# A change to a kernel

A Trainium2 kernel in Tile for eight cores. Each change is traced through the code before it is run; then its result is given, and at the end why.

## The inputs

From the reference program:

~~~python
kernel_name = 'mk_sandwich_d1_jaxref_r8_9cdc19'
_drawn_inputs = setup_float32
def setup_float32(seed: int=0):
    np.random.seed(seed)
    _w = jnp.asarray
    def _L0_attn_setup():
        import jax, jax.numpy as jnp
        import numpy as np
        EPS = 1e-08
        def rms_norm(x, scale):
            d = x.shape[-1]
            norm = jnp.linalg.norm(x, ord=2, axis=-1, keepdims=True)
            rms = norm * d ** (-0.5)
            return scale * (x / (rms + EPS))
        key = jax.random.key(0)
        ks = jax.random.split(key, 4)
        B, N, C, H = (2, 256, 128, 16)
        hd = C // H
        x = jax.random.normal(ks[0], (B, N, C), dtype=jnp.float32)
        Wqkv = jax.random.normal(ks[1], (C, 3 * C), dtype=jnp.float32) * C ** (-0.5)
        Wproj = jax.random.normal(ks[2], (C, C), dtype=jnp.float32) * C ** (-0.5)
        bproj = jnp.zeros((C,), dtype=jnp.float32)
        q_scale = jnp.ones((hd,), dtype=jnp.float32)
        k_scale = jnp.ones((hd,), dtype=jnp.float32)
        return {'x': x, 'Wqkv': Wqkv, 'Wproj': Wproj, 'bproj': bproj, 'q_scale': q_scale, 'k_scale': k_scale}
    _L0_attn_in = _L0_attn_setup()
    def _L0_ffn_setup():
        import jax, jax.numpy as jnp
        import numpy as np
        E, K = (8, 2)
        DM, DE = (128, 352)
        B, S = (1, 256)
        EPS = 1e-06
        def _rmsnorm(x, w):
            var = jnp.mean(jnp.square(x), axis=-1, keepdims=True)
            return x * jax.lax.rsqrt(var + EPS) * w
        key = jax.random.key(0)
        kx, kg, k1, k2, k3 = jax.random.split(key, 5)
        def kaiming_uniform(k, shape, fan_in):
            bound = 1.0 / np.sqrt(fan_in)
            return jax.random.uniform(k, shape, jnp.float32, -bound, bound)
        return {'x': jax.random.normal(kx, (B, S, DM), jnp.float32), 'gate_w': kaiming_uniform(kg, (E, DM), DM), 'rms_w': jnp.ones((DM,), jnp.float32), 'W1': kaiming_uniform(k1, (E, DE, DM), DE * DM), 'W2': kaiming_uniform(k2, (E, DE, DM), DE * DM), 'W3': kaiming_uniform(k3, (E, DM, DE), DM * DE)}
    _L0_ffn_in = _L0_ffn_setup()
    _d = {'L0_attn_x': _L0_attn_in['x'], 'L0_attn_Wqkv': _L0_attn_in['Wqkv'], 'L0_attn_Wproj': _L0_attn_in['Wproj'], 'L0_attn_bproj': _L0_attn_in['bproj'], 'L0_attn_q_scale': _L0_attn_in['q_scale'], 'L0_attn_k_scale': _L0_attn_in['k_scale'], 'L0_ffn_gate_w': _L0_ffn_in['gate_w'], 'L0_ffn_rms_w': _L0_ffn_in['rms_w'], 'L0_ffn_W1': _L0_ffn_in['W1'], 'L0_ffn_W2': _L0_ffn_in['W2'], 'L0_ffn_W3': _L0_ffn_in['W3']}
    _x0 = _d['L0_attn_x']
    _d['L0_attn_x'] = jax.random.normal(jax.random.fold_in(jax.random.key(0), 1), (4, 512, 128), dtype=_x0.dtype)
    del _x0
    return _d
def setup_float32(seed=0):
    import zlib
    import numpy as np
    out = dict(_drawn_inputs(seed))
    spreads = {'L0_attn_bproj': (0.0, 0.1),
     'L0_attn_q_scale': (1.0, 0.2),
     'L0_attn_k_scale': (1.0, 0.2),
     'L0_ffn_rms_w': (1.0, 0.6)}
    factors = {'L0_ffn_gate_w': 47.621, 'L0_ffn_W1': 44.297, 'L0_ffn_W2': 43.579, 'L0_ffn_W3': 43.438}
    for name, (base, spread) in spreads.items():
        noise = np.random.default_rng([zlib.crc32(name.encode()), seed]).standard_normal(out[name].shape)
        drawn = base * np.exp(spread * noise) if base else spread * noise
        out[name] = jnp.asarray(drawn.astype(out[name].dtype))
    for name, factor in factors.items():
        out[name] = (out[name] * factor).astype(out[name].dtype)
    return out
def setup_inputs():
    return {k: jnp.asarray(v).astype(jnp.bfloat16) for k, v in setup_float32(0).items()}
~~~

## The kernel

This version passes the check below. Lines that stand in the diff are not repeated here, as marked.

~~~python
from contextlib import ExitStack
import concourse.bass as bass
import concourse.tile as tile
from concourse import mybir
from concourse.libnrt import ArmIdentity
from concourse.replica_groups import get_dma_mask_from_physical
F32 = mybir.dt.float32
BF = mybir.dt.bfloat16
I32 = mybir.dt.int32
ACT = mybir.ActivationFunctionType
OP = mybir.AluOpType
AX = mybir.AxisListType
ALL = [list(range(8))]
H, HD, C, DE, E = 16, 8, 128, 352, 8
WF = 1152
def input_shard_spec():
    r = ("core_a", "core_b", "hbm")
    return {
        "L0_attn_x": (("core_a", "core_b"), None, None),
        "L0_ffn_W1": (r, None, None),
        "L0_ffn_W2": (r, None, None),
        "L0_ffn_W3": (r, None, None),
    }
def _phys_of_rank(arm, r):
    want = arm.logical - arm.logical % 8 + r
    base = (int(arm) % 128) // 8 * 8
    for k in range(base, base + 8):
        a = ArmIdentity(k, n=128)
        if a.logical == want:
            return a.pa
    raise AssertionError("rank is not on this chip")
def kernel(tc, ins, outs):
    nc = tc.nc
    x_d = ins["L0_attn_x"]
    out_d = outs[0]
# ... lines 36 to 44 stand in the diff
        xa = sb.tile([128, 4, C], BF, name="xa")
        nc.sync.dma_start(out=xa[:].rearrange("p (g t) c -> p g (t c)", g=2), in_=x_d[0, :, :].rearrange("(g p t) c -> p g (t c)", g=2, t=2))
        wq = sb.tile([128, 384], BF, name="wq")
        nc.scalar.dma_start(out=wq[:], in_=ins["L0_attn_Wqkv"][:])
        nc.scalar.preload_act_table_set("natural_log_exp_and_others")
        half_pe = nc.tensor.partition_id() % 2
        ident = sb.tile([128, 128], BF, name="ident")
        nc.gpsimd.memset(ident[:], 0.0)
        nc.gpsimd.affine_select(out=ident[:], in_=ident[:], compare_op=OP.not_equal, fill=1.0, base=0, pattern=[[-1, 128]], channel_multiplier=1)
        blk = sb.tile([128, 16], BF, name="blk")
        nc.gpsimd.memset(blk[:], 1.0)
        nc.gpsimd.affine_select(out=blk[:], in_=blk[:], compare_op=OP.is_ge, fill=0.0, base=0, pattern=[[-8, 16]], channel_multiplier=1)
        nc.gpsimd.affine_select(out=blk[:], in_=blk[:], compare_op=OP.is_ge, fill=0.0, base=7, pattern=[[8, 16]], channel_multiplier=-1)
        mask = sb.tile([128, 16, 128], BF, name="mask")
        nc.gpsimd.tensor_copy(mask[:], blk[:].unsqueeze(2).to_broadcast([128, 16, 128]))
        kt_t = [sb.tile([128, 512], BF, name=f"kt{i}") for i in range(2)]
        nc.gpsimd.memset(kt_t[0][64:128, :], 1.0)
        nc.gpsimd.memset(kt_t[1][0:64, :], 1.0)
        va = sb.tile([128, 4, 16, 9], BF, name="va")
        nc.gpsimd.memset(va[:], 1.0)
        wn = sb.tile([128, 9, 128], BF, name="wn")
        nc.gpsimd.memset(wn[96:128, 2, :], 0.0)
        nc.gpsimd.memset(wn[96:128, 5, :], 0.0)
        nc.gpsimd.memset(wn[:, 8, 96:128], 0.0)
        big = sb.tile([128, 2, 8, 128], BF, name="big")
        nc.gpsimd.memset(big[:], 0.0)
        zeros = sb.tile([128, 512], BF, name="zeros")
        nc.vector.memset(zeros[:], 0.0)
        ones = sb.tile([128, 128], BF, name="ones")
        nc.vector.memset(ones[:], 1.0)
        tiny = sb.tile([128, 1], F32, name="tiny")
        nc.vector.memset(tiny[:], 1e-30)
        bias = sb.tile([128, 128], BF, name="bias")
        nc.vector.memset(bias[:], 0.0)
        half_v = nc.vector.partition_id() % 2
        cmat = sb.tile([128, 128], BF, name="cmat")
        nc.vector.tensor_scalar(out=cmat[:], in0=ident[:], scalar1=-1.0 / 128.0, scalar2=None, op0=OP.add)
        qks = sb.tile([128, 2], BF, name="qks")
        for i, n in ((0, "L0_attn_q_scale"), (1, "L0_attn_k_scale")):
            src = ins[n][:]
            nc.sync.dma_start(out=qks[:, i:i + 1], in_=bass.AP(src.tensor, src.offset, [[0, 16], [1, 8], [1, 1]]))
        for i, n in ((0, "L0_ffn_W1"), (3, "L0_ffn_W2")):
            w = ins[n]
            nc.sync.dma_start(out=wn[:, i:i + 2, :], in_=w[0, 0:256, :].rearrange("(k p) d -> p k d", p=128))
            nc.sync.dma_start(out=wn[0:96, i + 2, :], in_=w[0, 256:352, :])
        nc.sync.dma_start(out=wn[:, 6:9, :].rearrange("p k d -> p (k d)")[:, 0:352], in_=ins["L0_ffn_W3"][0, :, :])
        wp = sb.tile([128, 128], BF, name="wp")
        nc.sync.dma_start(out=wp[:], in_=ins["L0_attn_Wproj"][:])
        rms_w = sb.tile([128, 1], BF, name="rms_w")
        nc.sync.dma_start(out=rms_w[:], in_=ins["L0_ffn_rms_w"][:].rearrange("(p o) -> p o", o=1))
# ... lines 95 to 202 stand in the diff
                nc.tensor.matmul(s[:, j * 512:j * 512 + 512], lhsT=kt_t[lo][:, kt * 128:(kt + 1) * 128],
                                 rhs=qm[:, h0:h0 + 4, hf * 128:hf * 128 + 128], start=True, stop=True)
        def s_exp(u):
            pr = wk.tile([128, 8, 128], BF, tag="pr", name="pr")
            pr_t[u] = pr
            nc.scalar.activation(pr[:].rearrange("p h q -> p (h q)"), s_t[u][:], ACT.Exp)
# ... lines 209 to 215 stand in the diff
            for i in range(8):
                h = 8 * lo + i
                nc.tensor.matmul(o[:, h, :], lhsT=pr_t[u][:, i, :], rhs=va[:, kt, h, :], start=False, stop=(u % 8 == 7), skip_group_check=True)
        def newton(eng, u, tag):
            y = sb.tile([128, 1], F32, name="ny_" + tag)
            eng.tensor_scalar(out=y[:].bitcast(I32), in0=u.bitcast(I32), scalar1=-0.5, scalar2=float(0x5F3759DF), op0=OP.mult, op1=OP.add)
            hx = sb.tile([128, 1], F32, name="nh_" + tag)
            eng.tensor_scalar(out=hx[:], in0=u, scalar1=-0.5, scalar2=None, op0=OP.mult)
            for k in range(2):
                t = sb.tile([128, 1], F32, name=f"nt{k}_" + tag)
                if eng is nc.vector:
                    eng.scalar_tensor_tensor(out=t[:], in0=y[:], scalar=y[:], in1=hx[:], op0=OP.mult, op1=OP.mult)
                    eng.scalar_tensor_tensor(out=y[:], in0=t[:], scalar=1.5, in1=y[:], op0=OP.add, op1=OP.mult)
                else:
                    eng.tensor_tensor(out=t[:], in0=y[:], in1=y[:], op=OP.mult)
# ... lines 231 to 237 stand in the diff
            nc.vector.tensor_copy(xo[:], xa[:, bass.ds(half_v * 2, 2), :])
            mo = sb.tile([128, 2, 2], F32, name="mo")
            nc.vector.tensor_copy(mo[:], mv[:, bass.ds(half_v * 2, 2), :])
            vx = sb.tile([128, 2], F32, name="vx")
            nc.gpsimd.tensor_scalar(out=vx[:], in0=mo[:, :, 1], scalar1=NQ, scalar2=1e-11, op0=OP.mult, op1=OP.add)
            xc = sb.tile([128, 2, C], F32, name="xc")
            for t in range(2):
                nc.gpsimd.tensor_scalar(out=xc[:, t, :], in0=xo[:, t, :], scalar1=mo[:, t, 0:1], scalar2=None, op0=OP.subtract)
            G.update(mo=mo, vx=vx, xc=xc)
        def c_norm(hf):
            o = oacc[hf]
            rec = wk.tile([128, 16], F32, tag="rec", name="rec")
            nc.vector.reciprocal(rec[:], o[:, :, 8])
            at = wk.tile([128, 16, 8], BF, tag="at", name="at")
# ... lines 252 to 264 stand in the diff
        def c_stats(hf, fill=()):
            fill = list(fill)
            n = str(hf)
            pp, xc = G["pp", hf], G["xc"][:, hf, :]
            bs = sb.tile([128, 6], F32, name="bs" + n)
            nc.vector.bn_stats(out=bs[:], in_=pp[:])
            c2 = sb.tile([128, 1], F32, name="c2" + n)
            dmp = wk.tile([128, 128], F32, tag="dmp", name="dmp")
            nc.vector.tensor_tensor_reduce(out=dmp[:], in0=pp[:], in1=xc, scale=2.0 * NQ / 128.0, scalar=0.0, op0=OP.mult, op1=OP.add, accum_out=c2[:])
            m1 = sb.tile([128, 2], F32, name="m1" + n)
            nc.vector.bn_aggr(out=m1[:], in_=bs[:])
            u = sb.tile([128, 1], F32, name="u1" + n)
            nc.vector.tensor_scalar(out=u[:], in0=m1[:, 1:2], scalar1=1e-5, scalar2=None, op0=OP.add)
            vps = sb.tile([128, 1], F32, name="vps" + n)
            nc.vector.tensor_scalar(out=vps[:], in0=m1[:, 1:2], scalar1=NQ, scalar2=None, op0=OP.mult)
            if fill:
                fill.pop(0)()
            r1 = newton(nc.vector, u[:], "a" + n)
            a = sb.tile([128, 1], F32, name="a" + n)
            nc.vector.scalar_tensor_tensor(out=a[:], in0=vps[:], scalar=r1[:], in1=c2[:], op0=OP.mult, op1=OP.add)
            z = sb.tile([128, 128], F32, name="z" + n)
            v2 = sb.tile([128, 1], F32, name="v2" + n)
            nc.vector.scalar_tensor_tensor(out=z[:], in0=pp[:], scalar=r1[:], in1=xc, op0=OP.mult, op1=OP.add)
            nc.vector.scalar_tensor_tensor(out=v2[:], in0=a[:], scalar=r1[:], in1=G["vx"][:, hf:hf + 1], op0=OP.mult, op1=OP.add)
            nb = sb.tile([128, 1], F32, name="nb" + n)
            nc.vector.tensor_tensor(out=nb[:], in0=m1[:, 0:1], in1=r1[:], op=OP.mult)
            if fill:
                fill.pop(0)()
            sy = newton(nc.vector, v2[:], "b" + n)
            y = wk.tile([128, 128], BF, tag="y", name="y")
            nc.vector.tensor_scalar(out=y[:], in0=z[:], scalar1=nb[:], scalar2=sy[:], op0=OP.subtract, op1=OP.mult)
            while fill:
                fill.pop(0)()
            G["y", hf] = y
            uc = sb.tile([128, 1], F32, name="uc" + n)
            nc.gpsimd.tensor_scalar(out=uc[:], in0=v2[:], scalar1=1.0 / NQ, scalar2=1e-5, op0=OP.mult, op1=OP.add)
            r2 = newton(nc.gpsimd, uc[:], "c" + n)
            xf = sb.tile([128, 128], F32, name="xf" + n)
            nc.gpsimd.tensor_scalar(out=xf[:], in0=z[:], scalar1=nb[:], scalar2=r2[:], op0=OP.subtract, op1=OP.mult)
            x1 = sb.tile([128, 128], F32, name="x1" + n)
# ... lines 305 to 352 stand in the diff
            G["up", hf, p] = t
        def m_silu(hf, p):
            s = wk.tile([128, 8, 128], BF, tag="silu", name="silu")
# ... lines 356 to 362 stand in the diff
            G["gate", hf, g] = t
        def m_gcopy(hf, g):
            c = wk.tile([128, 4, 128], BF, tag="gcp", name="gcp", bufs=6)
            nc.scalar.copy(c[:], G["gate", hf, g][:])
            G["gate", hf, g] = c
        def m_hh(hf, g, eng=None):
            h = wk.tile([128, 4, 128], BF, tag="hh", name="hh", bufs=6)
            (eng or nc.vector).tensor_tensor(out=h[:], in0=G["silu", hf, g // 2][:, 4 * (g % 2):4 * (g % 2) + 4, :], in1=G["gate", hf, g][:], op=OP.mult)
# ... lines 371 to 377 stand in the diff
                nc.tensor.matmul(G["acc", hf][:], lhsT=G["hh", hf, g][:, i, :], rhs=wall[:, e, 768 + k * 128:768 + (k + 1) * 128], start=(c == 0), stop=(c == 23))
        def m_tail(hf):
            n = str(hf)
            f = sb.tile([128, 128], F32, name="f" + n)
            nc.vector.tensor_tensor(out=f[:], in0=G["acc", hf][:], in1=G["xf", hf][:], op=OP.add)
            u = sb.tile([128, 1], F32, name="u3" + n)
            dmp = wk.tile([128, 128], F32, tag="dmp", name="dmp")
            nc.vector.tensor_tensor_reduce(out=dmp[:], in0=f[:], in1=f[:], scale=1.0 / 128.0, scalar=1e-5, op0=OP.mult, op1=OP.add, accum_out=u[:])
            r3 = newton(nc.vector, u[:], "d" + n)
            fin = sb.tile([128, 128], BF, name="fin" + n)
            nc.vector.scalar_tensor_tensor(out=fin[:], in0=f[:], scalar=r3[:], in1=G["x1", hf][:], op0=OP.mult, op1=OP.add)
            return fin
        out_v = out_d.rearrange("b n c -> (b n) c").rearrange("(r p t) c -> t p r c", r=8, t=2)
        def gather(hf, fin):
            for arm in tc.SwitchCoreId([mybir.EngineType.Pool], n=128):
                rank = arm.logical % 8
                root = _phys_of_rank(arm, 0)
                if rank:
                    cc.remote_dma(big[:, hf, rank, :], fin[:], remote_sem=cc.sems[1 + hf], pid=root.pnc, routing_id=root.rid,
                                  dma_engine_mask=get_dma_mask_from_physical(arm.pa.phys, root.phys))
                else:
                    tot = sum(bin(get_dma_mask_from_physical(_phys_of_rank(arm, r).phys, root.phys)).count("1") for r in range(1, 8))
                    cc.wait_inc(cc.sems[1 + hf], tot, acquire=[big[:, hf, :, :]])
            nc.sync.dma_start(out=out_v[hf, :, 0, :], in_=fin[:])
            nc.sync.dma_start(out=out_v[hf, :, 1:8, :], in_=big[:, hf, 1:8, :])
        wmine = sb.tile([128, WF], BF, name="wmine")
# ... lines 404 to 410 stand in the diff
                    nc.tensor.transpose(d, wn[:, k, :], ident[:])
                else:
                    nc.tensor.matmul(d, lhsT=wn[:, k, :], rhs=cmat[:], start=True, stop=True)
            nc.vector.tensor_copy(wmine[:, a * 128:b * 128], pT[:, 0:(b - a) * 128])
        rmsf = sb.tile([128, 1], F32, name="rmsf")
# ... lines 416 to 422 stand in the diff
            for b in (2, 3):
                bcast_r(pbk[:, b * 128:(b + 1) * 128], b)
        def send_w():
            nonlocal cc
            cc = st.enter_context(tc.collective(replica_groups=ALL, shared_outs=[wall[:], big[:]], sems=3))
            inc = cc.remote_dma_broadcast_einops(wall[:], wmine[:], remote_sem=cc.sems[0], repeat="R p f -> S p R f")
# ... lines 429 to 444 stand in the diff
            7: [lambda: c_norm(0)],
            8: [lambda: c_tr(0)],
            9: [lambda: c_proj(0), lambda: c_stats(0)],
            13: [lambda: c_yT(0)],
            14: [lambda: c_router(0)],
        }
        for u in range(16):
            s_exp(u)
            if u + 2 < 16:
                s_mm(u + 2)
            pv_mm(u)
# ... lines 456 to 500 stand in the diff
        m_silu(1, 2)
        m_gate(1, 0)
# ... lines 503 to 521 stand in the diff
        f_a = m_tail(0)
        f_b = m_tail(1)
        man.__exit__(None, None, None)
        gather(0, f_a)
        gather(1, f_b)
~~~

## The check

Each version is built for the chip and then run in the instruction-level simulator with its race detector on. The run must end, and the outputs must be finite and agree with the reference within bounds. A version can fail by a data race, a semaphore race, a deadlock, NaN or inf, wrong values, a read of memory that it has not written, or a refusal by the build. The simulator fills memory that was never written with NaN and refuses most reads of bytes that still belong to an earlier tile. Tile gives a tile its slot at its first write; tiles of one tag take their slots in the order in which the code first writes them, while other ready work may be reordered; a deadlock over slots is found when the kernel is built.

## Change 1, to the kernel above

~~~diff
--- before.py
+++ after.py
@@ -36,9 +36,17 @@
     with ExitStack() as st:
         sb = st.enter_context(tc.tile_pool(name="sb", bufs=1))
         wk = st.enter_context(tc.tile_pool(name="wk", bufs=3))
-        ps_s = st.enter_context(tc.tile_pool(name="pss", bufs=2, space=bass.MemoryType.PSUM))
-        ps_acc = st.enter_context(tc.tile_pool(name="psa", bufs=2, space=bass.MemoryType.PSUM))
-        ps_mis = st.enter_context(tc.tile_pool(name="psm", bufs=2, space=bass.MemoryType.PSUM))
+        pool_ps = st.enter_context(tc.tile_pool(name="ps", bufs=1, space=bass.MemoryType.PSUM))
+        cnt = {"ps": 0, "m": 0, "s": 0}
+        def ps(bank, shape, dt, name):
+            cnt["ps"] += 1
+            return pool_ps.tile(shape, dt, name=f"{name}_{cnt['ps']}", offset=bank * 2048)
+        def ps_m(shape, dt, name):
+            cnt["m"] += 1
+            return ps(6 + cnt["m"] % 2, shape, dt, name)
+        def ps_s(shape, name):
+            cnt["s"] += 1
+            return ps(2 * (cnt["s"] % 2), shape, F32, name)
         ET = mybir.EngineType
         man = tc.manual_schedule(engines={ET.PE, ET.DVE, ET.Activation})
         man.__enter__()
@@ -95,108 +103,131 @@
         gw = sb.tile([8, 128], BF, name="gw")
         nc.sync.dma_start(out=gw[:], in_=ins["L0_ffn_gate_w"][:])
         nc.sync.dma_start(out=bias[0:1, :], in_=ins["L0_attn_bproj"][:].rearrange("(o c) -> o c", o=1))
-        warm = ps_acc.tile([128, 512], F32, tag="acc", name="warm")
+        warm = ps(5, [128, 256], F32, "warm")
         def spin(n):
             for _ in range(n):
-                nc.tensor.matmul(warm[:, 0:256], lhsT=zeros[:, 0:128], rhs=zeros[:, 0:256], start=True, stop=True)
+                nc.tensor.matmul(warm[:], lhsT=zeros[:, 0:128], rhs=zeros[:, 0:256], start=True, stop=True)
+        spin(3)
         mv = sb.tile([128, 4, 2], F32, name="mv")
         bss = sb.tile([128, 4, 6], F32, name="bss")
+        pxs = [ps(6 + g, [128, 256], BF, "px") for g in range(2)]
+        for t in range(4):
+            nc.tensor.transpose(pxs[t // 2][:, (t % 2) * 128:(t % 2) * 128 + 128], xa[:, t, :], ident[:])
+        pw = ps(4, [128, 384], F32, "pwc")
+        nc.tensor.matmul(pw[:], lhsT=cmat[:], rhs=wq[:], start=True, stop=True)
+        spin(1)
         for t in range(2):
             nc.vector.bn_stats(out=bss[:, t, :], in_=xa[:, t, :])
         xT = sb.tile([128, 512], BF, name="xT")
-        pxs = []
-        for g in range(2):
-            px = ps_mis.tile([128, 256], BF, tag="mis", name="px")
-            pxs.append(px)
-            for t in range(2):
-                nc.tensor.transpose(px[:, t * 128:(t + 1) * 128], xa[:, g * 2 + t, :], ident[:])
-        pw = ps_acc.tile([128, 512], F32, tag="acc", name="pwc")
-        nc.tensor.matmul(pw[:, 0:384], lhsT=cmat[:], rhs=wq[:], start=True, stop=True)
+        nc.vector.tensor_copy(xT[:, 0:256], pxs[0][:])
+        nc.vector.tensor_copy(xT[:, 256:512], pxs[1][:])
         wc = sb.tile([128, 384], BF, name="wc")
-        nc.vector.tensor_copy(xT[:, 0:256], pxs[0][:])
-        nc.scalar.copy(xT[:, 256:512], pxs[1][:])
-        nc.scalar.copy(wc[:, 0:256], pw[:, 0:256])
-        nc.vector.tensor_copy(wc[:, 256:384], pw[:, 256:384])
-        spin(1)
-        f0 = ps_s.tile([128, 1024], F32, tag="s", name="f0")
-        f1 = ps_s.tile([128, 1024], F32, tag="s", name="f1")
-        pk, pq = f0[:, 0:512], f0[:, 512:768]
-        nc.tensor.matmul(pq, lhsT=wc[:, 0:128], rhs=xT[:, bass.ds(half_pe * 256, 256)], start=True, stop=True)
-        nc.tensor.matmul(pk[:, 0:256], lhsT=wc[:, 128:256], rhs=xT[:, 0:256], start=True, stop=True)
-        nc.tensor.matmul(pk[:, 256:512], lhsT=wc[:, 128:256], rhs=xT[:, 256:512], start=True, stop=True)
-        pv = f1[:, 0:512].rearrange("p (t c) -> p t c", t=4)
-        for t in range(4):
-            nc.tensor.matmul(pv[:, t, :], lhsT=xT[:, t * 128:(t + 1) * 128], rhs=wc[:, 256:384], start=True, stop=True)
+        nc.scalar.copy(wc[:], pw[:])
         for t in range(2, 4):
             nc.vector.bn_stats(out=bss[:, t, :], in_=xa[:, t, :])
         for t in range(4):
             nc.vector.bn_aggr(out=mv[:, t, :], in_=bss[:, t, :])
         ve = sb.tile([128, 4], F32, name="ve")
         nc.vector.tensor_scalar(out=ve[:], in0=mv[:, :, 1], scalar1=1e-5, scalar2=None, op0=OP.add)
+        lq, lk = wc[:, 0:128], wc[:, 128:256]
+        own = bass.ds(half_pe * 256, 256)
+        pq_a = ps(0, [128, 256], F32, "pqa")
+        pk_a = ps(1, [128, 256], F32, "pka")
+        pq_b = ps(6, [128, 256], F32, "pqb")
+        pk_b = ps(7, [128, 256], F32, "pkb")
+        pk2 = ps(3, [128, 256], F32, "pk2")
+        pv = ps(2, [128, 4, 128], F32, "pv")
+        nc.tensor.matmul(pk_a[:], lhsT=lk, rhs=xT[:, 0:256], start=True, stop=True)
+        nc.tensor.matmul(pk_b[:], lhsT=lk, rhs=xT[:, 0:256], start=True, stop=True)
+        nc.tensor.matmul(pq_a[:], lhsT=lq, rhs=xT[:, own], start=True, stop=True)
+        nc.tensor.matmul(pq_b[:], lhsT=lq, rhs=xT[:, own], start=True, stop=True)
+        nc.tensor.matmul(pk2[:], lhsT=lk, rhs=xT[:, 256:512], start=True, stop=True)
+        lv = sb.tile([128, 4], F32, name="lv")
+        sd = sb.tile([128, 4], F32, name="sd")
         sq = sb.tile([128, 768], BF, name="sq")
         kq = sb.tile([128, 768], BF, name="kq")
-        nc.scalar.activation(sq[:, 512:768], pq, ACT.Square)
-        nc.scalar.activation(sq[:, 0:512], pk, ACT.Square)
-        nc.vector.tensor_copy(kq[:, 0:512], pk)
-        nc.vector.tensor_copy(kq[:, 512:768], pq)
-        lv = sb.tile([128, 4], F32, name="lv")
+        nc.scalar.activation(sq[:, 0:256], pk_a[:], ACT.Square)
+        nc.scalar.activation(sq[:, 512:768], pq_a[:], ACT.Square)
         nc.scalar.activation(lv[:], ve[:], ACT.Ln)
-        sd = sb.tile([128, 4], F32, name="sd")
         nc.scalar.activation(sd[:], lv[:], ACT.Exp, scale=0.5)
-        spin(1)
-        pss = f1[:, 512:608].rearrange("p (b h) -> p b h", b=6)
-        for b in (4, 5, 0, 1, 2, 3):
-            nc.tensor.matmul(pss[:, b, :], lhsT=sq[:, b * 128:(b + 1) * 128], rhs=blk[:], start=True, stop=True)
+        nc.vector.tensor_copy(kq[:, 0:256], pk_b[:])
+        nc.vector.tensor_copy(kq[:, 512:768], pq_b[:])
+        for t in range(4):
+            nc.tensor.matmul(pv[:, t, :], lhsT=xT[:, t * 128:(t + 1) * 128], rhs=wc[:, 256:384], start=True, stop=True)
+        pss1 = ps(0, [128, 4, 16], F32, "pss")
+        for j, b in enumerate((0, 1, 4, 5)):
+            nc.tensor.matmul(pss1[:, j, :], lhsT=sq[:, b * 128:(b + 1) * 128], rhs=blk[:], start=True, stop=True)
         esd = sb.tile([128, 6], F32, name="esd")
-        nc.vector.tensor_scalar(out=esd[:, 0:4], in0=sd[:], scalar1=1e-8, scalar2=None, op0=OP.mult)
-        nc.vector.tensor_copy(esd[:, 4:6], esd[:, bass.ds(half_v * 2, 2)])
+        nc.vector.tensor_scalar(out=esd[:, 0:2], in0=sd[:, 0:2], scalar1=1e-8, scalar2=None, op0=OP.mult)
+        nc.vector.tensor_scalar(out=esd[:, 4:6], in0=sd[:, 2:4], scalar1=1e-8, scalar2=None, op0=OP.mult)
+        nc.vector.tensor_copy(esd[:, 2:4], esd[:, bass.ds(half_v * 4, 2)])
         qs2 = sb.tile([128, 1], F32, name="qs2")
         nc.vector.tensor_scalar(out=qs2[:], in0=qks[:, 0:1], scalar1=qks[:, 1:2], scalar2=8.0 ** -0.5, op0=OP.mult, op1=OP.mult)
         rr = sb.tile([128, 6, 16], F32, name="rr")
         rb = sb.tile([128, 6, 16, 8], BF, name="rb")
-        nc.scalar.activation(rr[:], pss, ACT.Ln, scale=0.125, bias=tiny[:])
-        nc.scalar.activation(rr[:], rr[:], ACT.Exp, scale=0.5)
-        nc.vector.tensor_tensor(out=rr[:], in0=rr[:], in1=esd[:].unsqueeze(2).to_broadcast([128, 6, 16]), op=OP.add)
         rstd = sb.tile([128, 4], F32, name="rstd")
+        def r_a(a, b, src):
+            nc.scalar.activation(rr[:, a:b, :], src, ACT.Ln, scale=0.125, bias=tiny[:])
+            nc.scalar.activation(rr[:, a:b, :], rr[:, a:b, :], ACT.Exp, scale=0.5)
+            nc.vector.tensor_tensor(out=rr[:, a:b, :], in0=rr[:, a:b, :], in1=esd[:, a:b].unsqueeze(2).to_broadcast([128, b - a, 16]), op=OP.add)
+        def r_exp(a, b):
+            nc.scalar.activation(rb[:, a:b, :, :], rr[:, a:b, :].unsqueeze(3).to_broadcast([128, b - a, 16, 8]), ACT.Exp, scale=-1.0)
+        r_a(0, 4, pss1[:])
+        nc.vector.tensor_copy(kq[:, 256:512], pk2[:])
         nc.scalar.activation(rstd[:], lv[:], ACT.Exp, scale=-0.5)
-        nc.scalar.activation(rr[:], rr[:], ACT.Ln)
-        for a, b in ((0, 2), (4, 6), (2, 4)):
-            nc.scalar.activation(rb[:, a:b, :, :], rr[:, a:b, :].unsqueeze(3).to_broadcast([128, 2, 16, 8]), ACT.Exp, scale=-1.0)
-        spin(5)
+        nc.scalar.activation(rr[:, 0:4, :], rr[:, 0:4, :], ACT.Ln)
+        r_exp(0, 2)
+        r_exp(2, 3)
+        nc.scalar.activation(sq[:, 256:512], kq[:, 256:512], ACT.Square)
+        r_exp(3, 4)
+        spin(6)
         qT = sb.tile([128, 256], BF, name="qT")
         qm = sb.tile([128, 16, 256], BF, name="qm")
-        pbq = ps_mis.tile([128, 512], F32, tag="mis", name="pbq")
-        pbk = ps_mis.tile([128, 512], F32, tag="mis", name="pbk")
+        pbk = ps(7, [128, 256], F32, "pbk")
+        pbq = ps(6, [128, 128], F32, "pbq")
         def bcast_r(dst, b):
             nc.tensor.matmul(dst, lhsT=rb[:, b, :, :].rearrange("p h c -> p (h c)"), rhs=ident[:], start=True, stop=True)
-        for b in (0, 1):
-            bcast_r(pbk[:, b * 128:(b + 1) * 128], b)
-        for b in (4, 5):
-            bcast_r(pbq[:, (b - 4) * 128:(b - 3) * 128], b)
+        bcast_r(pbk[:, 0:128], 0)
+        bcast_r(pbk[:, 128:256], 1)
+        bcast_r(pbq[:], 2)
         def qmask(o, n, h0, nh):
             nc.vector.tensor_tensor(out=qm[:, h0:h0 + nh, o:o + n], in0=qT[:, o:o + n].unsqueeze(1).to_broadcast([128, nh, n]),
                                     in1=mask[:, h0:h0 + nh, 0:n], op=OP.mult)
-        def kmul(lo, g):
+        def kmul(lo, g, src):
             r, c = slice(64 * lo, 64 * lo + 64), slice(g * 256, g * 256 + 256)
-            nc.vector.tensor_tensor(out=kt_t[lo][r, c], in0=kq[r, c], in1=pbk[r, c], op=OP.mult)
+            nc.vector.tensor_tensor(out=kt_t[lo][r, c], in0=kq[r, c], in1=src[r, :], op=OP.mult)
         def vmul(g):
             nc.vector.tensor_tensor(out=va[:, 2 * g:2 * g + 2, :, 0:8], in0=pv[:, 2 * g:2 * g + 2, :].rearrange("p t (h c) -> p t h c", c=8),
                                     in1=rstd[:, 2 * g:2 * g + 2].unsqueeze(2).unsqueeze(3).to_broadcast([128, 2, 16, 8]), op=OP.mult)
-        def qscale(t):
+        def qscale(t, src):
             nc.vector.scalar_tensor_tensor(out=qT[:, t * 128:t * 128 + 128], in0=kq[:, 512 + t * 128:640 + t * 128], scalar=qs2[:],
-                                           in1=pbq[:, t * 128:t * 128 + 128], op0=OP.mult, op1=OP.mult)
+                                           in1=src, op0=OP.mult, op1=OP.mult)
         vmul(0)
         vmul(1)
-        kmul(0, 0)
-        qscale(0)
+        kmul(0, 0, pbk)
+        qscale(0, pbq[:])
         qmask(0, 128, 0, 4)
         qmask(0, 128, 4, 4)
         spin(3)
+        def second_keys():
+            pss2 = ps(4, [128, 2, 16], F32, "pss")
+            for j in range(2):
+                nc.tensor.matmul(pss2[:, j, :], lhsT=sq[:, (2 + j) * 128:(3 + j) * 128], rhs=blk[:], start=True, stop=True)
+            r_a(4, 6, pss2[:])
+            nc.scalar.activation(rr[:, 4:6, :], rr[:, 4:6, :], ACT.Ln)
+            r_exp(4, 6)
+        def second_mul():
+            G["pb2"] = p = ps(4, [128, 384], F32, "pb2")
+            for j in range(2):
+                bcast_r(p[:, j * 128:(j + 1) * 128], 4 + j)
+            bcast_r(p[:, 256:384], 3)
+        G = {}
+        second_keys()
         UN = [(hf, kt, lo) for hf in range(2) for kt, lo in ((0, 0), (1, 0), (0, 1), (1, 1), (2, 0), (3, 0), (2, 1), (3, 1))]
         oacc, s_t, pr_t = {}, {}, {}
         def s_mm(u):
             hf, kt, lo = UN[u]
-            s = ps_s.tile([128, 1024], F32, tag="s", name="s")
+            s = ps_s([128, 1024], "s")
             s_t[u] = s
             for j in range(2):
                 h0 = 8 * lo + 4 * j
@@ -209,7 +240,7 @@
         def pv_mm(u):
             hf, kt, lo = UN[u]
             if u % 8 == 0:
-                o = ps_acc.tile([128, 16, 9], F32, tag="acc", name=f"o{hf}")
+                o = ps(5 - hf, [128, 16, 9], F32, "o")
                 oacc[hf] = o
                 nc.tensor.matmul(o[:].rearrange("p h c -> p (h c)"), lhsT=zeros[:, 0:128], rhs=zeros[:, 0:144], start=True, stop=False, skip_group_check=True)
             o = oacc[hf]
@@ -231,7 +262,6 @@
                     eng.tensor_tensor(out=t[:], in0=t[:], in1=hx[:], op=OP.mult)
                     eng.tensor_scalar(out=y[:], in0=t[:], scalar1=1.5, scalar2=y[:], op0=OP.add, op1=OP.mult)
             return y
-        G = {}
         NQ = 1.0 + 1e-6
         def own_tokens():
             xo = sb.tile([128, 2, C], BF, name="xo")
@@ -252,13 +282,13 @@
             nc.vector.tensor_tensor(out=at[:], in0=o[:, :, 0:8], in1=rec[:].unsqueeze(2).to_broadcast([128, 16, 8]), op=OP.mult)
             G["at", hf] = at
         def c_tr(hf):
-            pa = ps_mis.tile([128, 128], BF, tag="mis", name="pa")
+            pa = ps_m([128, 128], BF, "pa")
             nc.tensor.transpose(pa[:], G["at", hf][:].rearrange("p h c -> p (h c)"), ident[:])
             aT = wk.tile([128, 128], BF, tag="aT", name="aT")
             nc.vector.tensor_copy(aT[:], pa[:])
             G["aT", hf] = aT
         def c_proj(hf):
-            pp = ps_mis.tile([128, 128], F32, tag="mis", name="pp")
+            pp = ps(5 - hf, [128, 128], F32, "pp")
             nc.tensor.matmul(pp[:], lhsT=ones[:], rhs=bias[:], start=True, stop=False)
             nc.tensor.matmul(pp[:], lhsT=G["aT", hf][:], rhs=wp[:], start=False, stop=True)
             G["pp", hf] = pp
@@ -305,48 +335,44 @@
             nc.gpsimd.tensor_scalar(out=x1[:], in0=z[:], scalar1=nb[:], scalar2=G["mo"][:, hf, 0:1], op0=OP.subtract, op1=OP.add)
             G["xf", hf], G["x1", hf] = xf, x1
         def c_yT(hf):
-            py = ps_mis.tile([128, 128], BF, tag="mis", name="py")
+            py = ps_m([128, 128], BF, "py")
             nc.tensor.transpose(py[:], G["y", hf][:], ident[:])
             yT = sb.tile([128, 128], BF, name=f"yT{hf}")
             nc.vector.tensor_scalar(out=yT[:], in0=py[:], scalar1=rmsf[:], scalar2=None, op0=OP.mult)
             G["yT", hf] = yT
         def c_router(hf):
             n = str(hf)
-            pl = ps_mis.tile([128, 8], F32, tag="mis", name="pl")
+            pl = ps_m([128, 8], F32, "pl")
             nc.tensor.matmul(pl[:], lhsT=G["yT", hf][:], rhs=gT[:], start=True, stop=True)
             t8 = sb.tile([128, 8], F32, name="t8" + n)
             nc.vector.max(out=t8[:], in_=pl[:])
             d = sb.tile([128, 1], F32, name="d" + n)
             nc.vector.tensor_tensor(out=d[:], in0=t8[:, 0:1], in1=t8[:, 1:2], op=OP.subtract)
             th = sb.tile([128, 1], F32, name="th" + n)
-            if hf == 0:
-                ex = sb.tile([128, 1], F32, name="ex" + n)
-                nc.scalar.activation(ex[:], d[:], ACT.Exp, scale=-1.0)
-            else:
-                nc.scalar.activation(th[:], d[:], ACT.Tanh, scale=0.5)
+            G["d", hf], G["th", hf] = d, th
             wb = sb.tile([128, 8], F32, name="wb" + n)
             nc.vector.tensor_scalar(out=wb[:], in0=pl[:], scalar1=t8[:, 1:2], scalar2=0.5, op0=OP.is_ge, op1=OP.mult)
             wa = sb.tile([128, 8], F32, name="wa" + n)
             nc.vector.scalar_tensor_tensor(out=wa[:], in0=pl[:], scalar=t8[:, 0:1], in1=wb[:], op0=OP.is_ge, op1=OP.subtract)
-            if hf == 0:
-                e1 = sb.tile([128, 1], F32, name="e1" + n)
-                nc.vector.tensor_scalar(out=e1[:], in0=ex[:], scalar1=1.0, scalar2=None, op0=OP.add)
-                nc.vector.reciprocal(e1[:], e1[:])
-                e2 = sb.tile([128, 1], F32, name="e2" + n)
-                nc.vector.tensor_scalar(out=e2[:], in0=ex[:], scalar1=-1.0, scalar2=1.0, op0=OP.mult, op1=OP.add)
-                nc.vector.tensor_tensor(out=th[:], in0=e2[:], in1=e1[:], op=OP.mult)
+            G["wab", hf] = (wa, wb)
+        def c_tanh(hf):
+            nc.scalar.activation(G["th", hf][:], G["d", hf][:], ACT.Tanh, scale=0.5)
+        def c_weights(hf):
+            n = str(hf)
+            th = G["th", hf]
+            wa, wb = G["wab", hf]
             w = sb.tile([128, 8], BF, name="w" + n)
             nc.vector.scalar_tensor_tensor(out=w[:], in0=wa[:], scalar=th[:], in1=wb[:], op0=OP.mult, op1=OP.add)
             G["w", hf] = w
             G["yw", hf] = sb.tile([128, 8, 128], BF, name="yw" + n)
         def c_bcast(hf, q):
-            pb = ps_mis.tile([128, 4, 128], F32, tag="mis", name="pb")
+            pb = ps_m([128, 4, 128], F32, "pb")
             w, yw = G["w", hf], G["yw", hf]
             for e in range(4):
                 nc.tensor.matmul(pb[:, e, :], lhsT=w[:, 4 * q + e:4 * q + e + 1].to_broadcast([128, 128]), rhs=ident[:], start=True, stop=True)
             nc.vector.tensor_tensor(out=yw[:, 4 * q:4 * q + 4, :], in0=pb[:], in1=G["yT", hf][:].unsqueeze(1).to_broadcast([128, 4, 128]), op=OP.mult)
         def m_up(hf, p):
-            t = ps_s.tile([128, 2, 4, 128], F32, tag="s", name="up")
+            t = ps_s([128, 2, 4, 128], "up")
             for i in range(8):
                 e, k = divmod(8 * p + i, 3)
                 nc.tensor.matmul(t[:, i // 4, i % 4, :], lhsT=wall[:, e, k * 128:(k + 1) * 128], rhs=G["yT", hf][:], start=True, stop=True)
@@ -356,7 +382,7 @@
             nc.scalar.activation(s[:].rearrange("p k t -> p (k t)"), G["up", hf, p][:].rearrange("p a k t -> p (a k t)"), ACT.Silu)
             G["silu", hf, p] = s
         def m_gate(hf, g):
-            t = ps_mis.tile([128, 4, 128], F32, tag="mis", name="gate")
+            t = ps_m([128, 4, 128], F32, "gate")
             for i in range(4):
                 e, k = divmod(4 * g + i, 3)
                 nc.tensor.matmul(t[:, i, :], lhsT=wall[:, e, 384 + k * 128:384 + (k + 1) * 128], rhs=G["yw", hf][:, e, :], start=True, stop=True)
@@ -371,7 +397,7 @@
             G["hh", hf, g] = h
         def m_out(hf, g):
             if g == 0:
-                G["acc", hf] = ps_acc.tile([128, 128], F32, tag="acc", name=f"acc{hf}")
+                G["acc", hf] = ps(5 - hf, [128, 128], F32, "acc")
             for i in range(4):
                 c = 4 * g + i
                 e, k = divmod(c, 3)
@@ -404,7 +430,7 @@
         wall = sb.tile([128, 8, WF], BF, name="wall")
         def w_prep(a, b):
             dt = BF if b <= 6 else F32
-            pT = ps_mis.tile([128, 512], dt, tag="mis", name="pT")
+            pT = ps_m([128, 512], dt, "pT")
             for k in range(a, b):
                 d = pT[:, (k - a) * 128:(k - a + 1) * 128]
                 if k < 6:
@@ -416,7 +442,7 @@
         gT = sb.tile([128, 8], BF, name="gT")
         def small_w():
             nc.vector.tensor_copy(rmsf[:], rms_w[:])
-            pg_ = ps_mis.tile([128, 8], BF, tag="mis", name="pgT")
+            pg_ = ps_m([128, 8], BF, "pgT")
             nc.tensor.transpose(pg_[:], gw[:], ident[0:8, 0:8])
             nc.vector.tensor_copy(gT[:], pg_[:])
         def early2():
@@ -429,16 +455,17 @@
             cc.wait_inc(cc.sems[0], inc, acquire=[wall[:]])
         cc = None
         s_mm(0)
-        early2()
+        second_mul()
         qmask(0, 128, 8, 4)
-        kmul(1, 0)
+        kmul(1, 0, pbk)
         qmask(0, 128, 12, 4)
-        kmul(0, 1)
-        kmul(1, 1)
+        kmul(0, 1, G["pb2"][:, 0:256])
+        kmul(1, 1, G["pb2"][:, 0:256])
+        qscale(1, G["pb2"][:, 256:384])
         s_mm(1)
         side = {
             0: [lambda: w_prep(0, 3)],
-            1: [lambda: w_prep(3, 6), lambda: qscale(1)],
+            1: [lambda: w_prep(3, 6)],
             2: [lambda: w_prep(6, 9), send_w, lambda: qmask(128, 128, 0, 8)],
             3: [small_w, lambda: qmask(128, 128, 8, 8)],
             4: [own_tokens],
@@ -456,45 +483,48 @@
             for fn in side.get(u, ()):
                 fn()
         V, P = nc.vector, nc.gpsimd
+        nc.scalar.preload_act_table_set("silu_and_others")
+        c_tanh(0)
         c_norm(1)
         m_up(0, 0)
+        c_tr(1)
+        m_up(0, 1)
+        c_proj(1)
+        c_weights(0)
         m_silu(0, 0)
+        m_silu(0, 1)
         c_bcast(0, 0)
-        c_tr(1)
         c_bcast(0, 1)
-        c_proj(1)
-        m_up(0, 1)
+        m_up(0, 2)
         m_gate(0, 0)
         m_gcopy(0, 0)
         m_gate(0, 1)
         m_gcopy(0, 1)
-        m_silu(0, 1)
+        m_silu(0, 2)
         m_gate(0, 2)
         m_gcopy(0, 2)
-        m_up(0, 2)
         m_gate(0, 3)
         m_gcopy(0, 3)
-        m_silu(0, 2)
         m_gate(0, 4)
         m_gcopy(0, 4)
         m_gate(0, 5)
         m_gcopy(0, 5)
         m_hh(0, 1, P)
         m_hh(0, 3, P)
-        c_stats(1, [lambda: m_hh(0, 0), lambda: m_hh(0, 2), lambda: m_hh(0, 4)])
+        c_stats(1, [lambda: m_hh(0, 0), lambda: m_hh(0, 2)])
         m_out(0, 0)
         m_out(0, 1)
         m_out(0, 2)
         c_yT(1)
-        m_hh(0, 5)
+        m_hh(0, 4)
         m_up(1, 0)
+        c_router(1)
         m_silu(1, 0)
-        c_router(1)
+        c_tanh(1)
         m_up(1, 1)
         m_silu(1, 1)
-        m_out(0, 3)
-        m_out(0, 4)
-        m_out(0, 5)
+        c_weights(1)
+        m_hh(0, 5)
         c_bcast(1, 0)
         c_bcast(1, 1)
         m_up(1, 2)
@@ -503,19 +533,22 @@
         m_gate(1, 1)
         m_hh(1, 0)
         m_hh(1, 1)
+        m_out(0, 3)
+        m_out(0, 4)
+        m_out(0, 5)
         m_gate(1, 2)
         m_gcopy(1, 2)
         m_out(1, 0)
         m_gate(1, 3)
         m_gcopy(1, 3)
         m_hh(1, 2)
-        m_hh(1, 3)
         m_out(1, 1)
         m_gate(1, 4)
+        m_hh(1, 3)
         m_gate(1, 5)
         m_hh(1, 4)
+        m_out(1, 2)
         m_hh(1, 5)
-        m_out(1, 2)
         m_out(1, 3)
         m_out(1, 4)
         m_out(1, 5)
~~~

### Trace

1. The diff, in order.
 - Pools: three rotating PSUM pools become one `bufs=1` pool. Its tiles sit at `offset=bank * 2048`: `ps` takes a named bank, `ps_m` alternates 7,6,7,…, `ps_s` alternates bank pairs 2-3, 0-1, ….
 - Front end: px, pwc, pq_a/b, pk_a/b, pk2, pv, pss1 get fixed banks. Blocks of `rr`, `rb`, `esd` are reordered. Second keys and second query tile go to `second_keys` and `second_mul`. `G = {}` moves up.
 - o, pp and acc go to `5 - hf`; pa, py, pl, pb, gate, pT, pgT to `ps_m`; s and up to `ps_s`.
 - Router is split into `c_router`, `c_tanh`, `c_weights`. `early2()` becomes `second_mul()`; `qscale(1)` moves ahead of `s_mm(1)`.
 - Tail: new order of m_up, m_silu, m_hh, m_out, and a preload of "silu_and_others".

2. Sizes. The widest one-bank tiles are [128,512] F32 and [128,4,128] F32, 2048 bytes. s and up are 4096 bytes at bank 0 or 2. Bank 7 ends at 16384, the partition's PSUM. Each matmul output stays inside one bank: s is written in halves of 512 columns, up by `t[:, i // 4, i % 4, :]`. Every tile starts at its bank's first byte, so successive tenants overlap in bytes as well as in bank.

3. Banks 6 and 7, front end: does a later tenant come before the last read of an earlier one? px0 and px1 are read by the two `tensor_copy(xT…)` before pq_b and pk_b. Those are read by `kq[:, 512:768]` and `kq[:, 0:256]`. Then pbk (7) and pbq (6) follow; pbq's last read is `qscale(0, pbq[:])`, pbk's is `kmul(1, 0, pbk)`. The first `ps_m` call is `w_prep(0, 3)` at u=0: 6 + 1 % 2 = 7, after that kmul in code. The second is bank 6. No overlap of lifetimes.

4. Banks 0 to 4, front end. pq_a (0) is read by a Square before pss1 (0), whose matmuls need that `sq` anyway. pss1 is read by `r_a(0, 4, …)`. pk_a (1) is read by Square. pv (2) is read by vmul(0) and vmul(1). pk2 (3) is read by one DVE copy; the later Square reads `kq`, not PSUM. s_mm(0) has count 1 and takes banks 2-3; s_mm(1) takes 0-1. Both stand after those reads. Bank 4: pwc is read by `scalar.copy(wc…)`, then pss2, read by `r_a(4, 6, …)`, then pb2, read by two kmuls and `qscale(1, …)`, then o1 at u=8.

5. Is the reordered block map right? pss1 takes sq blocks 0,1,4,5, which are keys 0,1 and queries 0,1, into rr 0..3; pss2 takes sq 2,3 into rr 4,5. `esd[:, 0:2]` gets sd 0,1; `esd[:, 4:6]` gets sd 2,3; `esd[:, bass.ds(half_v * 4, 2)]` is columns 0:2 or 4:6, filling 2:4. For half 1 that is sd 2,3, the own tokens. Both sources are written just above it. Consumers: bcast 0 and 1 to pbk, 2 to pbq, then 4, 5 and 3 to pb2 at 0:128, 128:256, 256:384. kmul(·,1) reads pb2 0:256 and qscale(1) reads 256:384. The map agrees throughout.

6. New reads before a write? `sq[:, 256:512]` is squared from `kq[:, 256:512]`, written by the pk2 copy just above; pss2 reads it later. `rb[:, 3]` comes from `r_exp(3, 4)`, `rb[:, 4:6]` from second_keys, both before second_mul. `G = {}` precedes `second_keys()`, and the old later assignment is removed, so `G["pb2"]` survives. The old early2 indexes pbk past 256, but its one printed call is gone, and a body that is not called does nothing.

7. A cycle between engines at second_keys? PE: spin, pss2 matmuls, s_mm(0), pb2 matmuls. ACT: Ln, Exp, wait for DVE's add, Ln, Exp. DVE: kmul(0,0), qscale(0), two qmasks, then that add. pss2 needs earlier `sq` and the earlier copy of pwc out of bank 4; s_mm(0) needs kmul, the qmasks and the reads of pv and pk2, all ahead of the add. Each wait points backwards in code order.

8. Rotation in the loop. s_mm(u+2) takes the pair of s(u), whose `s_exp(u)` stands one line before: at u=0 pair 2-3, at u=7 (s_mm(9)) pair 0-1, and at u=13 s_mm(15) takes 0-1. Then m_up(0,0) has count 17 (2-3, after s14) and m_up(0,1) 18 (0-1, after s15). m_up(0,2) is 19, after m_silu(0,0); m_up(1,0) 20 after silu(0,1); m_up(1,1) 21 after silu(0,2); m_up(1,2) 22 after silu(1,0). All read before reuse.

9. `ps_m` in the tail. pT takes 7,6,7; pgT 6; pa0 7; py0 6; pl0 7; pa1 6; pb 7,6; gates(0,·) 7,6,7,6,7,6 with a gcopy after each. Then py1 7, pl1 6, pb 7,6; gate(1,0) 7 and gate(1,1) 6 are read by hh(1,0) and hh(1,1) before gate(1,2) and gate(1,3). Those are gcopied before gate(1,4) and gate(1,5). c_weights reads `wa`, `wb` and `th` in SBUF, so pl is finished within c_router.

10. Banks 5 and 4, with accumulation bits. Spins on warm (5) end before o0 at u=0. o0 is last read in c_norm(0) at u=7; pp0 is written at u=9 and read by c_stats(0); acc0 follows in m_out(0,0). On bank 4, o1 is read by c_norm(1), then pp1, read by c_stats(1), then acc1. The Trainium skill's PSUM page says a `first_mm` clears the bits of the whole bank over the written quadrants. No other group starts in bank 5 during o0 or acc0, nor in bank 4 during o1, pp1 or acc1: pb2's starts are all earlier. The sums stay whole.

11. Could the moved m_out calls starve the `hh` tag (6 slots)? First writes run hh01, 03, 00, 02, 04, 05, 10, 11. hh(1,1) is written before `m_out(0, 3)` in code. m_out(0,0), (0,1), (0,2) came earlier, so three slots are free. Even on a strict rotation, hh(1,1) would wait for m_out(0,3), which PE reaches straight after gate(1,1) and which needs only hh03. No cycle. silu has 3 slots: silu(1,2) needs hh(0,4) and hh(0,5), both issued before it. gcp: (1,2) reuses a slot read by the earlier hh calls.

12. Router. tanh(d/2) equals (1-e^-d)/(1+e^-d), the removed form. c_tanh(0) precedes c_weights(0), which precedes c_bcast(0,·); half 1 keeps that order. The passing half 1 already used Tanh. The set name is new in the printed lines, and the Trainium skill does not say which functions that set holds; its ScalarE page says that a load is put before any activation that needs one, so values do not hang on the preload.

13. Operands: GpSimd's `hh` inputs are silu and gcp tiles in SBUF. DVE ops take one PSUM input each (kmul, qscale, vmul, yw), as the skill's PSUM page requires. PSUM writes come only from PE.

14. Forecast: no fault appears. The riskiest access is bank reuse through explicit offsets, s_mm(0) over pv and pk2 especially; `vmul(0)`, `vmul(1)` and the pk2 copy, issued before it, close that. What remains open is the build's treatment of overlapping offset tiles and of the new table-set name.

Verdict before the run: it passes the check (chance of passing: 80 in 100).

### Result

The version passed the check.

## Why change 1 passed

A near version deadlocked:

~~~text
concourse.bass_interp.DeadlockException: Deadlock detected!
Tile pb_47_661 (needed by I-662, InstMatmult from kernel.py::372) is waiting for a slot of tag 'offset=12288 bytes=2048 bufs=1 align_bytes=32' of pool 'ps' (bufs=1); all of that tag's slots are held by pp_45_645.
If the tiles on a line above must be live at the same time, raise bufs= for their tag or give some of them another tag.
If tiles on the same bytes must be live at the same time, give one of them other bytes, for example with offset= or a larger ring window.
Core 0, ins I-663, InstMatmult from kernel.py::372 deadlocked waiting for instruction I-662, InstMatmult from kernel.py::372 to start in instruction I-663
[cut]
~~~

From that version to this one:

~~~diff
--- before.py
+++ after.py
@@ -289,5 +289,5 @@
             G["aT", hf] = aT
         def c_proj(hf):
-            pp = ps_m([128, 128], F32, "pp")
+            pp = ps(5 - hf, [128, 128], F32, "pp")
             nc.tensor.matmul(pp[:], lhsT=ones[:], rhs=bias[:], start=True, stop=False)
             nc.tensor.matmul(pp[:], lhsT=G["aT", hf][:], rhs=wp[:], start=False, stop=True)
~~~

The tightest place is the life of `pp` in half 1. `c_proj(1)` writes it early, but it is read only in `c_stats(1)`, which stands after `c_bcast(0, 0)`, `c_bcast(0, 1)` and all six `m_gate(0, ·)` calls. Those eight tiles alternate between banks 7 and 6 through `ps_m`.

`pp = ps(5 - hf, [128, 128], F32, "pp")` puts this tile in bank 4. Its earlier tenant there, `o`, is finished in `c_norm(1)`, and its next, `acc`, first appears in `m_out(1, 0)`, after `c_stats(1)`.

The near version drew `pp` from `ps_m`. There the half-1 `pp` is the tenth draw (bank 6), and the two `pb` tiles are draws eleven (bank 7) and twelve (bank 6). Offset 12288 is bank 6, and the message names `pb_47_661` waiting on `pp_45_645`. PE stops at that matmul. DVE, under `manual_schedule`, likely stops at the `yw` multiply of `c_bcast(0, 1)`, which stands before the `c_stats(1)` reads that would release `pp`.

The kernel before the change also kept `pp` in the shared tag `mis`, but that tag had two interchangeable slots, so `gate` tiles could keep reusing the other one. A fixed offset removes that choice. The rule comes from the message: a tile at an offset waits for the holder of those bytes.

On a chip. No chip run of this version is shown, and a pass in the simulator leaves that open.

The trace in hindsight. Step 10 decided it: it follows bank 4 from o1 through pp1 "read by c_stats(1), then acc1", which is the placement the near version lacked. It argued there chiefly from accumulation bits and did not ask what a `pp` in the `ps_m` rotation would have blocked. Steps 8 and 9 recount correctly: draws 17 to 22 of `ps_s`, and 7 and 6 for the two `pb` tiles of half 0. The pass settles both doubts left in step 14 for the build and simulator: tiles overlapping at explicit offsets are accepted and take turns, and the set name "silu_and_others" is accepted. Step 12 rightly left that set's contents unstated.

To carry over. When rotating PSUM pools become fixed banks, list each bank's tenants in code order and check that no tile's last use waits, through data or through in-order engine work, on the next tenant's first write. A long-lived tile inside a strict alternation is the first place to look.
